# A change to a kernel

A Trainium2 kernel in Tile for eight cores. Each change is traced through the code before it is run; then its result is given, and at the end why.

## The reference

~~~python
import numpy as np
import jax
import jax.numpy as jnp
def _softmax(x, axis=-1):
    return jax.nn.softmax(x, axis=axis)
def _gelu(x):
    return jax.nn.gelu(x, approximate=True)
def _silu(x):
    return jax.nn.silu(x)
def _sigmoid(x):
    return jax.nn.sigmoid(x)
def _layernorm(x, axis=-1, eps=1e-05):
    m = jnp.mean(x, axis=axis, keepdims=True)
    v = jnp.var(x, axis=axis, keepdims=True)
    return (x - m) / jnp.sqrt(v + eps)
def _scatter_add(tgt, idx, src, axis=0):
    return tgt.at[idx].add(src)
def _segment_sum(src, seg, n):
    return jax.ops.segment_sum(src, seg, n)
kernel_name = 'mk_macaron_d1_jaxref_r8_fd63cd'
def setup_float32(seed: int=0):
    np.random.seed(seed)
    _w = jnp.asarray
    def _L0_attn_setup():
        import jax, jax.numpy as jnp
        import numpy as np
        B, N, D = (2, 256, 128)
        H, FD, HD = (16, 16, 64)
        ENC = 64
        EPS = 1e-12
        RD = 4.0
        RRD = 2.0
        R2 = float(np.sqrt(2.0))
        def taylor_exp(x):
            x2 = (x[..., :, None] * x[..., None, :]).reshape(*x.shape[:-1], FD * FD) / R2
            return jnp.concatenate([jnp.ones_like(x[..., :1]), x / RRD, x2 / RD], axis=-1)
        key = jax.random.key(0)
        ks = jax.random.split(key, 7)
        s = 1.0 / np.sqrt(D)
        x = jax.random.normal(ks[0], (B, N, D), dtype=jnp.float32)
        Wq = jax.random.normal(ks[1], (H * FD, D), dtype=jnp.float32) * s
        Wk = jax.random.normal(ks[2], (H * FD, D), dtype=jnp.float32) * s
        Wv = jax.random.normal(ks[3], (H * HD, D), dtype=jnp.float32) * s
        Wk_enc = jax.random.normal(ks[4], (H * FD, D), dtype=jnp.float32) * s
        Wv_enc = jax.random.normal(ks[5], (H * HD, D), dtype=jnp.float32) * s
        Wout = jax.random.normal(ks[6], (D, H * HD), dtype=jnp.float32) * s
        return {'x': x, 'Wq': Wq, 'Wk': Wk, 'Wv': Wv, 'Wk_enc': Wk_enc, 'Wv_enc': Wv_enc, 'Wout': Wout}
    _L0_attn_in = _L0_attn_setup()
    def _L0_ffn_setup():
        import jax, jax.numpy as jnp
        import numpy as np
        from math import ceil
        CAPACITY_FACTOR = 2.0
        MIN_CAPACITY = 4
        key = jax.random.key(0)
        ks = jax.random.split(key, 4)
        B, S, D, Di, E = (4, 256, 128, 512, 8)
        x = jax.random.normal(ks[0], (B, S, D), dtype=jnp.float32)
        Wr = jax.random.normal(ks[1], (D, E), dtype=jnp.float32) * D ** (-0.5)
        W1 = jax.random.normal(ks[2], (E, D, Di), dtype=jnp.float32) * D ** (-0.5)
        b1 = jnp.zeros((E, Di), dtype=jnp.float32)
        W2 = jax.random.normal(ks[3], (E, Di, D), dtype=jnp.float32) * Di ** (-0.5)
        b2 = jnp.zeros((E, D), dtype=jnp.float32)
        return {'x': x, 'Wr': Wr, 'W1': W1, 'b1': b1, 'W2': W2, 'b2': b2}
    _L0_ffn_in = _L0_ffn_setup()
    _d = {'L0_attn_x': _L0_attn_in['x'], 'L0_attn_Wq': _L0_attn_in['Wq'], 'L0_attn_Wk': _L0_attn_in['Wk'], 'L0_attn_Wv': _L0_attn_in['Wv'], 'L0_attn_Wk_enc': _L0_attn_in['Wk_enc'], 'L0_attn_Wv_enc': _L0_attn_in['Wv_enc'], 'L0_attn_Wout': _L0_attn_in['Wout'], 'L0_ffn_Wr': _L0_ffn_in['Wr'], 'L0_ffn_W1': _L0_ffn_in['W1'], 'L0_ffn_b1': _L0_ffn_in['b1'], 'L0_ffn_W2': _L0_ffn_in['W2'], 'L0_ffn_b2': _L0_ffn_in['b2']}
    _x0 = _d['L0_attn_x']
    _d['L0_attn_x'] = jax.random.normal(jax.random.fold_in(jax.random.key(0), 1), (16, 256, 128), dtype=_x0.dtype)
    del _x0
    return _d
def reference_float32(L0_attn_x, L0_attn_Wq, L0_attn_Wk, L0_attn_Wv, L0_attn_Wk_enc, L0_attn_Wv_enc, L0_attn_Wout, L0_ffn_Wr, L0_ffn_W1, L0_ffn_b1, L0_ffn_W2, L0_ffn_b2):
    def _L0_attn_ref(x, Wq, Wk, Wv, Wk_enc, Wv_enc, Wout):
        import jax, jax.numpy as jnp
        import numpy as np
        B, N, D = (2, 256, 128)
        H, FD, HD = (16, 16, 64)
        ENC = 64
        EPS = 1e-12
        RD = 4.0
        RRD = 2.0
        R2 = float(np.sqrt(2.0))
        def taylor_exp(x):
            x2 = (x[..., :, None] * x[..., None, :]).reshape(*x.shape[:-1], FD * FD) / R2
            return jnp.concatenate([jnp.ones_like(x[..., :1]), x / RRD, x2 / RD], axis=-1)
        b, n, _ = x.shape
        q = (x @ Wq.T).reshape(b, n, H, FD).transpose(0, 2, 1, 3)
        k = (x @ Wk.T).reshape(b, n, H, FD).transpose(0, 2, 1, 3)
        v = (x @ Wv.T).reshape(b, n, H, HD).transpose(0, 2, 1, 3)
        x_enc = x[:, :ENC]
        k_enc = (x_enc @ Wk_enc.T).reshape(b, ENC, H, FD).transpose(0, 2, 1, 3)
        v_enc = (x_enc @ Wv_enc.T).reshape(b, ENC, H, HD).transpose(0, 2, 1, 3)
        k_enc_f = taylor_exp(k_enc)
        q_f = taylor_exp(q)
        k_f = taylor_exp(k)
        A_qk = jnp.einsum('bhnd,bhmd->bhnm', q_f, k_f)
        A_qk = jnp.tril(A_qk)
        y1 = jnp.einsum('bhnm,bhme->bhne', A_qk, v)
        A_qk2 = jnp.einsum('bhnd,bhmd->bhnm', q_f, k_enc_f)
        y2 = jnp.einsum('bhnm,bhme->bhne', A_qk2, v_enc)
        k_state = k_enc_f.sum(axis=2, keepdims=True) + jnp.cumsum(k_f, axis=2)
        z = 1.0 / ((q_f * k_state).sum(axis=-1) + EPS)
        out = (y1 + y2) * z[..., None]
        out = out.transpose(0, 2, 1, 3).reshape(b, n, H * HD)
        return out @ Wout.T
    def _L0_ffn_ref(x, Wr, W1, b1, W2, b2):
        import jax, jax.numpy as jnp
        import numpy as np
        from math import ceil
        CAPACITY_FACTOR = 2.0
        MIN_CAPACITY = 4
        B, S, D = x.shape
        E = Wr.shape[1]
        N = B * S
        k = max(MIN_CAPACITY, ceil(N * CAPACITY_FACTOR / E))
        xt = x.reshape(N, D)
        scores = jax.nn.softmax(xt @ Wr, axis=-1)
        G, idx = jax.lax.top_k(scores.T, k)
        X_in = xt[idx]
        h = jax.nn.gelu(jnp.einsum('ekd,edh->ekh', X_in, W1) + b1[:, None, :], approximate=False)
        X_e = jnp.einsum('ekh,ehd->ekd', h, W2) + b2[:, None, :]
        contrib = (G[..., None] * X_e).reshape(E * k, D)
        out = jnp.zeros((N, D), dtype=x.dtype).at[idx.reshape(-1)].add(contrib)
        return out.reshape(B, S, D)
    x = L0_attn_x
    x = x + 0.5 * _L0_ffn_ref(_layernorm(x, axis=-1), L0_ffn_Wr, L0_ffn_W1, L0_ffn_b1, L0_ffn_W2, L0_ffn_b2)
    x = x + _L0_attn_ref(_layernorm(x, axis=-1), L0_attn_Wq, L0_attn_Wk, L0_attn_Wv, L0_attn_Wk_enc, L0_attn_Wv_enc, L0_attn_Wout)
    x = x + 0.5 * _L0_ffn_ref(_layernorm(x, axis=-1), L0_ffn_Wr, L0_ffn_W1, L0_ffn_b1, L0_ffn_W2, L0_ffn_b2)
    return x
_drawn_inputs = setup_float32
def setup_float32(seed=0):
    import zlib
    import numpy as np
    out = dict(_drawn_inputs(seed))
    spreads = {'L0_ffn_b1': (0.0, 0.1), 'L0_ffn_b2': (0.0, 0.1)}
    factors = {}
    for name, (base, spread) in spreads.items():
        noise = np.random.default_rng([zlib.crc32(name.encode()), seed]).standard_normal(out[name].shape)
        drawn = base * np.exp(spread * noise) if base else spread * noise
        out[name] = jnp.asarray(drawn.astype(out[name].dtype))
    for name, factor in factors.items():
        out[name] = (out[name] * factor).astype(out[name].dtype)
    return out
def setup_inputs():
    return {k: jnp.asarray(v).astype(jnp.bfloat16) for k, v in setup_float32(0).items()}
def reference(**inputs):
    out = reference_float32(**{k: v.astype(jnp.float32) for k, v in inputs.items()})
    return jax.tree.map(lambda v: v.astype(jnp.bfloat16), out)
~~~

## The kernel

This version passes the check below.

~~~python
from contextlib import nullcontext
import numpy as np
import ml_dtypes
import concourse.bass as bass
from concourse import mybir
from concourse.libnrt import ArmIdentity, PhysicalAddress, get_dma_mask_from_physical
F32 = mybir.dt.float32
BF16 = mybir.dt.bfloat16
F16 = mybir.dt.float16
ACTF = mybir.ActivationFunctionType
ALU = mybir.AluOpType
AX = mybir.AxisListType
GROUPS = [list(range(8))]
NT = 16
ROUNDS = 5
HP = 400
PH = 1
ACTX = (3,5,7,9,10)
CAP = 1024
VT0 = (0,0,1,0)
def input_shard_spec():
    c8 = ("core_a", "core_b", "hbm")
    return {"L0_attn_x": (c8, None, None), "L0_attn_Wq": (c8, None), "L0_attn_Wk": (c8, None), "L0_attn_Wk_enc": (c8, None),
            "L0_attn_Wv": (c8, None), "L0_attn_Wv_enc": (c8, None), "L0_attn_Wout": (None, c8)}
def _consts():
    bf = ml_dtypes.bfloat16
    p = np.arange(128)
    t = p % NT
    dif = np.eye(128)
    dif[127, :] -= 1.0
    cb = np.concatenate([np.eye(128), dif], 1).astype(np.float32).astype(bf)
    offs = [(t + 1) / 17.0 ** (r + 1) for r in range(ROUNDS)] + [0.0 * t]
    selt = (t[:, None] == np.arange(NT + 1)[None, :])
    upd = np.zeros((128, ROUNDS, NT + 1))
    for r in range(ROUNDS):
        upd[:, r, :NT] = -(17.0 ** -(r + 1))
        upd[:, r, NT] = NT * 17.0 ** -(r + 1) + offs[r + 1] - (offs[r] if r else 0.0)
    msk = np.stack([(p // 16) % 2 == 0, (p // 16) % 2 == 1], 1)
    cf = np.concatenate([np.eye(128), offs[0][:, None], msk, selt, upd.reshape(128, -1)], 1).astype(np.float32)
    return cb, cf
class Pump:
    def __init__(self):
        self.q = []
    def add(self, gen):
        self.q.append([gen, 0])
    def slot(self):
        for it in list(self.q):
            if it[1] > 0:
                it[1] -= 1
                continue
            try:
                n = next(it[0])
                it[1] = (n or 1) - 1
            except StopIteration:
                self.q.remove(it)
    def drain(self):
        while self.q:
            for it in self.q:
                it[1] = 0
            self.slot()
def kernel(tc, ins, outs):
    nc = tc.nc
    x_in = ins["L0_attn_x"]
    out = outs[0]
    V, S, G, T = nc.vector, nc.scalar, nc.gpsimd, nc.tensor
    with tc.sbuf_pool(name="cst", bufs=1) as cp, tc.sbuf_pool(name="wk", bufs=2) as wp, \
            tc.psum_pool(name="ps", bufs=2) as pp:
        def px_t(dt=F32, name="px"):
            return pp.tile([128, 512], dt, name=name, tag="px", bufs=2)
        def one(dt=F32, name="one"):
            return pp.tile([128, 512 if dt == F32 else 1024], dt, name=name, tag="one", bufs=2)
        def big(name="big"):
            return pp.tile([128, 512], F32, name=name, tag="big", bufs=3)
        def aux(dt=F32, name="aux"):
            return pp.tile([128, 512 if dt == F32 else 1024], dt, name=name, tag="aux", bufs=1)
        cb_, cf_ = _consts()
        xb = cp.tile([128, 4, 128], BF16, name="xb")
        nc.sync.dma_start(out=xb[:], in_=x_in[:, :, :].rearrange("b (c p) d -> p (b c) d", p=128))
        cb = cp.tile([128, 256], BF16, name="cb")
        S.dma_start(out=cb[:], in_=nc.inline_tensor(cb_, name="c_b")[:, :])
        wr = cp.tile([128, 8], BF16, name="wr")
        S.dma_start(out=wr[:], in_=ins["L0_ffn_Wr"][:, :])
        S.preload_act_table_set("gelu_and_others")
        cf = cp.tile(list(cf_.shape), F32, name="cf")
        nc.sync.dma_start(out=cf[:], in_=nc.inline_tensor(cf_, name="c_f")[:, :])
        w1 = cp.tile([128, 8, 512], BF16, name="w1")
        w1p = cp.tile([128, 8, 512], BF16, name="w1p")
        w2 = cp.tile([128, 8, 4, 128], BF16, name="w2")
        w1r = cp.tile([128, 6, 512], BF16, name="w1r")
        w1rs = ins["L0_ffn_W1"][:, 127:128, :].rearrange("e d h -> d e h").to_broadcast([128, 8, 512])
        w1s = ins["L0_ffn_W1"][:, :, :].rearrange("e d h -> d e h")
        w2s = ins["L0_ffn_W2"][:, :, :].rearrange("e (p c) d -> p e c d", c=4)
        nc.sync.dma_start(out=w1[:, 0:2], in_=w1s[:, 0:2])
        nc.sync.dma_start(out=w1p[127:128, :, :], in_=ins["L0_ffn_b1"][:, :])
        nc.sync.dma_start(out=w1[:, 2:4], in_=w1s[:, 2:4])
        wnat = cp.tile([128, 4, 128], BF16, name="wnat")
        for j, k in enumerate(("Wv", "Wv_enc", "Wout")):
            nc.sync.dma_start(out=wnat[:, j, :], in_=ins["L0_attn_" + k][:, :])
        for j, k in enumerate(("Wq", "Wk", "Wk_enc")):
            nc.sync.dma_start(out=wnat[32 * j:32 * j + 32, 3, :], in_=ins["L0_attn_" + k][:, :])
        nc.sync.dma_start(out=w2[:, 0:2], in_=w2s[:, 0:2])
        nc.sync.dma_start(out=w1r[:, 0:2], in_=w1rs[:, 2:4])
        nc.sync.dma_start(out=w1[:, 4:8], in_=w1s[:, 4:8])
        nc.sync.dma_start(out=w2[:, 2:4], in_=w2s[:, 2:4])
        nc.sync.dma_start(out=w1r[:, 2:6], in_=w1rs[:, 4:8])
        nc.sync.dma_start(out=w2[:, 4:8], in_=w2s[:, 4:8])
        identb, dif = cb[:, 0:128], cb[:, 128:256]
        identf = cf[:, 0:128]
        thr0 = cf[:, 128:129]
        mska = cf[:, 129:131]
        NU = ROUNDS * (NT + 1)
        warm = cp.tile([128, 512], BF16, name="warm")
        V.memset(warm[:], 1.0)
        nhalf = cp.tile([128, 4], F32, name="nhalf")
        V.memset(nhalf[:], -0.5)
        nones = cp.tile([128, 128], F32, name="nones")
        V.memset(nones[:], -1.0 / 128)
        hib = {}
        for f in (1, 2):
            for b in range(2):
                h = cp.tile([128, 2, 128], BF16, name="hi%d%d" % (f, b))
                G.memset(h[:, :, 127:128], 1.0)
                hib[f, b] = h
        gbp = [cp.tile([128, 128], BF16, name="gbp%d" % f) for f in range(2)]
        for f in range(2):
            G.memset(gbp[f][:], 0.0)
        def prep_w1(e, eng):
            p = px_t(name="pw")
            T.matmul(p[:], lhsT=dif, rhs=w1[:, e, :], start=True, stop=True)
            if eng is S:
                S.copy(w1p[0:127, e, :], p[0:127, :])
            else:
                V.tensor_copy(w1p[0:127, e, :], p[0:127, :])
        def sub_w1(e, ne):
            V.tensor_tensor(w1p[0:127, e:e + ne, :], w1[0:127, e:e + ne, :], w1r[0:127, e - 2:e - 2 + ne, :], ALU.subtract)
        def eng_last(eng):
            return [i for i in nc.cur_bb.bb.instructions if i.engine == eng][-1]
        def dve_last():
            return [i for i in nc.cur_bb.bb.instructions if i.engine == mybir.EngineType.DVE][-1]
        last = {}
        def stats(x, nm, b):
            st = wp.tile([128, 2, 6], F32, name=nm + "st", tag="st", bufs=2)
            mv = wp.tile([128, 2, 2], F32, name=nm + "mv", tag="mv", bufs=4)
            for k in range(2):
                V.bn_stats(st[:, k, :], x[:, 2 * b + k, :])
            for k in range(2):
                V.bn_aggr(mv[:, k, :], st[:, k, :])
            ve = wp.tile([128, 2], F32, name=nm + "ve", tag="ve", bufs=2)
            V.tensor_scalar(ve[:], mv[:, :, 1], 1e-5, None, ALU.add)
            rs = wp.tile([128, 2], F32, name=nm + "rs", tag="rs", bufs=4)
            last["pow"] = G.tensor_tensor(rs[:], ve[:], nhalf[:, 0:2], ALU.pow).ins
            return mv, rs
        def hi_of(x, nm, b, mv, rs, eng=None):
            hi = hib[1 if nm == "f1" else 2, b]
            for k in range(2):
                (eng or V).tensor_scalar(hi[:, k, 0:127], x[:, 2 * b + k, 0:127], mv[:, k, 0:1], rs[:, k:k + 1], ALU.subtract, ALU.mult)
            return hi
        def hi_T(hi, hiT, b):
            pt = one(BF16, name="pt")
            for k in range(2):
                T.transpose(pt[:, k * 128:(k + 1) * 128], hi[:, k, :], identb)
            V.tensor_copy(hiT[:, b * 256:(b + 1) * 256], pt[:, 0:256])
        def xhat1(x, nm, b, mv, rs, hiT):
            hi_T(hi_of(x, nm, b, mv, rs), hiT, b)
        wrc = cp.tile([128, 8], F32, name="wrc")
        def scores(nm, pl, b0, nb, rss, sc, scr):
            raw = pl.rearrange("p (b e) -> p b e", e=8)
            mx = wp.tile([128, nb], F32, name=nm + "mx", tag="mx", bufs=2)
            V.tensor_reduce(mx[:], raw, AX.X, ALU.max)
            lg = wp.tile([128, nb, 8], F32, name=nm + "lg", tag="lg", bufs=2)
            V.tensor_tensor(lg[:], raw, mx[:, :, None].to_broadcast([128, nb, 8]), ALU.subtract)
            for j, rs in enumerate(rss):
                V.tensor_tensor(lg[:, 2 * j:2 * j + 2], lg[:, 2 * j:2 * j + 2], rs[:, :, None].to_broadcast([128, 2, 8]), ALU.mult)
            th = wp.tile([128, nb, 8], F32, name=nm + "th", tag="th", bufs=2)
            S.activation(th[:], lg[:], ACTF.Tanh, scale=-0.5)
            V.tensor_scalar(th[:], th[:], 1.0, None, ALU.add)
            V.reciprocal(th[:], th[:])
            V.tensor_scalar(th[:], th[:], 2.0, -1.0, ALU.mult, ALU.add)
            sm = wp.tile([128, nb], F32, name=nm + "sm", tag="sm", bufs=2)
            V.tensor_reduce(sm[:], th[:], AX.X, ALU.add)
            V.reciprocal(sm[:], sm[:])
            for j in range(nb // 2):
                V.tensor_tensor(scr[:, b0 + 2 * j:b0 + 2 * j + 2], th[:, 2 * j:2 * j + 2, :, None].to_broadcast([128, 2, 8, NT]),
                                sm[:, 2 * j:2 * j + 2, None, None].to_broadcast([128, 2, 8, NT]), ALU.mult)
            V.tensor_tensor(sc[:, b0:b0 + nb, :], th[:],
                            sm[:, :, None].to_broadcast([128, nb, 8]), ALU.mult)
        def keyrep(nm, scr, kb, b):
            kT = one(name="kT")
            for k in range(2):
                T.transpose(kT[:, k * 128:(k + 1) * 128], scr[:, 2 * b + k].rearrange("p e t -> p (e t)"), identf)
            (S.copy if nm == "f2" and b == 0 else V.tensor_copy)(kb[:, b * 256:(b + 1) * 256], kT[:, 0:256])
        def pool_last():
            return [i for i in nc.cur_bb.bb.instructions if i.engine == mybir.EngineType.Pool][-1]
        def search(nm, sc, kb, gates, wait1, wait2):
            fi = 0 if nm == "f1" else 1
            if nm == "f1":
                yield 2
                with tc.issue_after([i for i in nc.cur_bb.bb.instructions if i.engine == mybir.EngineType.PE][-1]):
                    keyrep("f1", scr, kb1, 0)
                    keyrep("f1", scr, kb1, 1)
            vals = cp.tile([128, 512], F32, name=nm + "vals")
            with tc.collective(replica_groups=GROUPS, shared_outs=[vals[:]], sems=1) as cc:
                inc = cc.remote_dma_broadcast_einops(vals[:], kb[:], remote_sem=cc.sems[0],
                                                     rearrange="R (S t) n -> S (R t) n")
                cc.wait_inc(cc.sems[0], inc, acquire=[vals[:]])
            if nm == "f1":
                late_dmas()
                gather_weights()
            yield wait1
            upd = upds[fi]
            thr = thr0
            def count(thr):
                junk = wp.tile([128, 512], BF16, name=nm + "junk", tag="junk")
                cnt = wp.tile([128, 1], F16, name=nm + "cnt", tag="cnt")
                cnt_ins[0] = V.tensor_scalar(junk[:], vals[:], thr, None, ALU.is_ge, ALU.add, accum_out=cnt[:])
                return cnt
            cnt_ins = [None]
            n0 = len(nc.cur_bb.bb.instructions)
            with tc.issue_after(last["evac"]):
                cnt = count(thr)
            last["hold"] = [i for i in nc.cur_bb.bb.instructions[n0:] if i.engine == mybir.EngineType.DVE][0]
            if True:
                for r in range(ROUNDS):
                    pc = aux(name="pc")
                    yield 2 if r or nm == "f1" else 1
                    with tc.issue_after(eng_last(mybir.EngineType.PE)):
                        T.matmul(pc[:, 0:NT + 1], lhsT=cnt[:, 0:1].to_broadcast([128, 128]), rhs=selt[:], start=True, stop=True)
                    if nm == "f2" and r < PH:
                        last["pehold"] = eng_last(mybir.EngineType.PE)
                    if r:
                        V.tensor_tensor(upd[:, r, NT:NT + 1], thr, upd[:, r, NT:NT + 1], ALU.add)
                    jk = wp.tile([128, NT + 1], F32, name=nm + "jk", tag="jk")
                    thrt = wp.tile([128, 1], F32, name=nm + "thr", tag="thr", bufs=3)
                    V.scalar_tensor_tensor(jk[:], pc[:, 0:NT + 1], CAP - 0.5, upd[:, r, :], ALU.is_lt, ALU.mult, accum_out=thrt[:])
                    thr = thrt[:, 0:1]
                    if r + 1 < ROUNDS:
                        cnt = count(thr)
            lov = thrt
            trecv = wp.tile([128, 8, 1], F32, name=nm + "trecv", tag="trecv")
            with tc.collective(replica_groups=GROUPS, shared_outs=[trecv[:]], sems=1) as cc:
                inc = cc.remote_dma_broadcast_einops(trecv[:], lov[:], remote_sem=cc.sems[0],
                                                     repeat="R p f -> S p R f")
                cc.wait_inc(cc.sems[0], inc, acquire=[trecv[:]])
            yield wait2
            yield from hp(gating(nm, fi, trecv, sc, gates))
        def gating(nm, fi, trecv, sc, gates):
            g = wp.tile([128, 4, 8], F32, name=nm + "g", tag="g")
            with tc.issue_after(last["evac"]):
                V.tensor_tensor(g[:], sc[:], trecv[:].rearrange("p r f -> p f r").to_broadcast([128, 4, 8]), ALU.is_ge)
            gf = wp.tile([128, 4, 8], F32, name=nm + "gf", tag="gf")
            V.scalar_tensor_tensor(gf[:], g[:], 0.5, sc[:], ALU.mult, ALU.mult)
            gb = gbp[fi]
            last["hold"] = V.tensor_copy(gb[:, 0:32], gf[:].rearrange("p b e -> p (b e)")).ins
            yield 1
            pg = aux(BF16, name="pg")
            with tc.issue_after(eng_last(mybir.EngineType.PE)):
                T.transpose(pg[:, 0:128], gb[:], identb)
            last["pehold"] = eng_last(mybir.EngineType.PE)
            gates["gf"] = gf
            for b in range(2):
                dg = wp.tile([128, 16, 128], BF16, name=nm + "dg", tag="dg%d" % b, bufs=1)
                gv = gf[:, 2 * b:2 * b + 2, :].rearrange("p k e -> p (k e)")
                nv, na = (0, 8) if b else (8, 0)
                if nm == "f1":
                    nv, na = (0, 0) if b else (7, 0)
                G.affine_select(dg[:, nv:16 - na, :], gv[:, nv:16 - na, None].to_broadcast([128, 16 - nv - na, 128]), [[0, 16 - nv - na], [1, 128]],
                                ALU.is_equal, 0.0, base=0, channel_multiplier=-1)
                for j in range(16 - na, 16):
                    S.activation(dg[:, j, :], identb, ACTF.Copy, scale=gv[:, j:j + 1])
                for j in range(nv):
                    V.tensor_scalar(dg[:, j, :], identb, gv[:, j:j + 1], None, ALU.mult)
                    if b == 0 and j == (6 if nm == 'f1' else 2):
                        gT = wp.tile([128, 128], BF16, name=nm + "gT", tag="gT")
                        V.tensor_copy(gT[:], pg[:, 0:128])
                        gates["gT"] = gT
                yield 2
                gates["dg%d" % b] = dg
        def hp(gen):
            while True:
                with tc.high_priority(offset=HP):
                    try:
                        n = next(gen)
                    except StopIteration:
                        return
                yield n
        def combine(nm, b, gates, xes, x, x_out):
            while "dg%d" % b not in gates or len(xes[b]) < 8:
                yield 1
            pa = (aux if b else one)(name="pa")
            T.matmul(pa[:, 0:256], lhsT=gates["gT"][:], rhs=b2bd[:, b * 256:(b + 1) * 256],
                     start=True, stop=False, skip_group_check=True)
            dg = gates["dg%d" % b]
            for e in range(8):
                for k in range(2):
                    T.matmul(pa[:, k * 128:(k + 1) * 128], lhsT=dg[:, k * 8 + e, :], rhs=xes[b][e][:, k * 128:(k + 1) * 128],
                             start=False, stop=e == 7, skip_group_check=True)
            last["pehold"] = eng_last(mybir.EngineType.PE)
            last["hold"] = V.tensor_tensor(x_out[:, 2 * b:2 * b + 2, :].rearrange("p b d -> p (b d)"), pa[:, 0:256],
                                           x[:, 2 * b:2 * b + 2, :].rearrange("p b d -> p (b d)"), ALU.add).ins
        units = [(b, e) for b in range(2) for e in range(8)]
        def ffn_main(nm, hiT, xes, pump, hook=None, pre=None):
            ph = {}
            hs = {}
            def w1m(u):
                b, e = units[u]
                if hook:
                    hook(u)
                h = wp.tile([128, 4, 256], BF16, name=nm + "h", tag="h", bufs=3)
                hold = last.pop("pehold", None)
                for cc in range(2):
                    p = big()
                    for c in range(2):
                        with tc.issue_after(hold) if hold is not None else nullcontext():
                          T.matmul(p[:, c * 256:(c + 1) * 256], lhsT=w1p[:, e, 2 * cc + c::4], rhs=hiT[:, b * 256:(b + 1) * 256],
                                 start=True, stop=True)
                    S.activation(h[:, 2 * cc:2 * cc + 2].rearrange("p c t -> p (c t)"), p[:], ACTF.Gelu)
                hs[u] = h
            w1m(0)
            if pre:
                pre()
            for u in range(16):
                b, e = units[u]
                if u + 1 < 16:
                    w1m(u + 1)
                pump.slot()
                h = hs.pop(u)
                px = px_t()
                for k in range(2):
                    for c in range(4):
                        T.matmul(px[:, k * 128:(k + 1) * 128], lhsT=h[:, c, k * 128:(k + 1) * 128], rhs=w2[:, e, c, :],
                                 start=(c == 0), stop=(c == 3))
                xe = wp.tile([128, 256], BF16, name=nm + "xe", tag="xe", bufs=16)
                if nm == "f2" and u in ACTX:
                    S.copy(xe[:], px[:, 0:256])
                else:
                    with tc.issue_after(last["hold"]) if last.get("hold") is not None else nullcontext():
                        last["evac"] = V.tensor_copy(xe[:], px[:, 0:256]).ins
                    last["hold"] = None
                xes[b].append(xe)
                pump.slot()
        def zero(t, sl=None):
            ap = t[:].bitcast(F32)
            G.memset(ap, 0.0)
        b2bd = cp.tile([128, 512], BF16, name="b2bd")
        zero(b2bd)
        def late_dmas():
            with tc.issue_after(pool_last()):
                zero(qpt[1])
                for e in every:
                    G.memset(e[:].rearrange("p r d -> p (r d)").bitcast(F32), 0.0)
            for b in range(4):
                nc.sync.dma_start(out=b2bd[8 * b:8 * b + 8, b * 128:(b + 1) * 128], in_=ins["L0_ffn_b2"][:, :])
        every = [cp.tile([128, 8, 256], BF16, name="every%d" % b) for b in range(2)]
        vt = cp.tile([128, 4, 16, 65], BF16, name="vt")
        vbdt = cp.tile([128, 2080], BF16, name="vbd")
        vbd = vbdt[:].rearrange("p (b r s e) -> p b r s e", b=2, r=8, s=2)
        G.memset(vt[:, :, :, 64:65], 1.0)
        zero(vbdt)
        for s in range(2):
            G.memset(vbd[64 * s:64 * s + 64, :, :, s, 64:65], 1.0)
        x1 = cp.tile([128, 4, 128], F32, name="x1")
        x2 = cp.tile([128, 4, 128], F32, name="x2")
        x3 = cp.tile([128, 4, 128], BF16, name="x3")
        hiT1 = cp.tile([128, 512], BF16, name="hiT1")
        hiT2 = cp.tile([128, 512], BF16, name="hiT2")
        xT = cp.tile([128, 512], F32, name="xT")
        xTb = cp.tile([128, 512], BF16, name="xTb")
        wr3 = cp.tile([128, 3, 8], BF16, name="wr3")
        wrt = cp.tile([128, 8], F32, name="wrt")
        sc1 = cp.tile([128, 4, 8], F32, name="sc1")
        sc2 = cp.tile([128, 4, 8], F32, name="sc2")
        kb1 = cp.tile([128, 512], F32, name="kb1")
        scr = cp.tile([128, 4, 8, NT], F32, name="scr")
        kb2 = cp.tile([128, 512], F32, name="kb2")
        selt = cp.tile([128, NT + 1], F16, name="selt")
        upds = [cp.tile([128, ROUNDS, NT + 1], F32, name="upd%d" % f) for f in range(2)]
        wrf = cp.tile([128, 8], F32, name="wrf")
        def dummy(n):
            for _ in range(n):
                T.matmul(pwm[:, 0:512], lhsT=warm[:, 0:128], rhs=warm[:], start=True, stop=True)
        pwm = big(name="pwm")
        with tc.manual_schedule(engines={mybir.EngineType.PE, mybir.EngineType.DVE, mybir.EngineType.Activation}):
            dummy(6)
            st0 = stats(xb, "f1", 0)
            pt = one(BF16, name="ptx")
            for b in range(4):
                T.transpose(pt[:, b * 128:(b + 1) * 128], xb[:, b, :], identb)
            S.copy(xTb[:], pt[:, 0:512])
            V.tensor_copy(wrf[:], wr[:])
            st1 = stats(xb, "f1", 1)
            ps = one(name="pse")
            T.matmul(ps[:, 0:8], lhsT=nones[:], rhs=wrf[:], start=True, stop=True)
            prep_w1(0, S)
            V.tensor_tensor(wrc[:], ps[:, 0:8], wrf[:], ALU.add)
            V.tensor_copy(wr3[:, 0, :], wrc[:])
            V.tensor_tensor(wrt[:], wrc[:], wr3[:, 0, :], ALU.subtract)
            hi0 = hi_of(xb, "f1", 0, *st0)
            V.tensor_copy(wr3[:, 1, :], wrt[:])
            V.tensor_tensor(wr3[:, 2, :], wrt[:], wr3[:, 1, :], ALU.subtract)
            dummy(1)
            hi_T(hi0, hiT1, 0)
            pl = px_t(name="pl")
            for b in range(4):
                for j in range(3):
                    T.matmul(pl[:, b * 8:(b + 1) * 8], lhsT=xTb[:, b * 128:(b + 1) * 128], rhs=wr3[:, j, :], start=j == 0, stop=j == 2)
            prep_w1(1, S)
        with tc.issue_after(last["pow"]):
            G.tensor_copy(selt[:], cf[:, 131:132 + NT])
            for u in upds:
                G.tensor_copy(u[:].rearrange("p r j -> p (r j)"), cf[:, 132 + NT:132 + NT + NU])
        with tc.high_priority():
            scores("f1", pl[:, 0:32], 0, 4, [st0[1], st1[1]], sc1, scr)
        xhat1(xb, "f1", 1, *st1, hiT1)
        wmine = cp.tile([128, 480], BF16, name="wmine")
        wall = cp.tile([128, 8, 480], BF16, name="wall")
        wqk = cp.tile([128, 3, 256], BF16, name="wqk")
        def weights():
            yield 1
            p = one(BF16, name="pwt")
            for j in range(4):
                n = 96 if j == 3 else 128
                T.transpose(p[:, j * 128:j * 128 + n], wnat[0:n, j, :], identb[0:n, 0:n])
            V.tensor_copy(wmine[:], p[:, 0:480])
        def gather_weights():
            with tc.collective(replica_groups=GROUPS, shared_outs=[wall[:]], sems=1) as cc:
                inc = cc.remote_dma_broadcast_einops(wall[:], wmine[:], remote_sem=cc.sems[0], repeat="R p f -> S p R f")
                cc.wait_inc(cc.sems[0], inc, acquire=[wall[:]])
            G.tensor_copy(wqk[:].rearrange("p j (r c) -> p j r c", r=8), wall[:, :, 384:480].rearrange("p r (j c) -> p j r c", j=3))
        q3 = cp.tile([128, 2, 2, 3, 256], BF16, name="q3")
        qpt = [cp.tile([128, 6144], BF16, name="qpad%d" % b) for b in range(2)]
        qpad = [q[:].rearrange("p (g i s n) -> p g i s n", g=2, i=4, s=3) for q in qpt]
        with tc.issue_after(last["pow"]):
            zero(qpt[0])
        kT_ = cp.tile([128, 2, 2, 256], BF16, name="kT_")
        kez = cp.tile([128, 2, 2, 2, 64], BF16, name="kez")
        xaT = cp.tile([128, 512], BF16, name="xaT")
        x1p = cp.tile([128, 4, 128], F32, name="x1p")
        xt2s = {}
        def attn_in(b):
            mv, rs = stats(x1, "at", b)
            yield 2
            xa = wp.tile([128, 2, 128], BF16, name="xa", tag="hi", bufs=2)
            for k in range(2):
                V.tensor_scalar(xa[:, k, :], x1[:, 2 * b + k, :], mv[:, k, 0:1], rs[:, k:k + 1], ALU.subtract, ALU.mult)
            yield 1
            pt = one(BF16, name="pt")
            for k in range(2):
                T.transpose(pt[:, k * 128:(k + 1) * 128], xa[:, k, :], identb)
            xt = xaT[:, b * 256:(b + 1) * 256]
            V.tensor_copy(xt, pt[:, 0:256])
            xt2s[b] = xt2 = wp.tile([128, 2, 64], BF16, name="xt2", tag="xt2", bufs=2)
            V.tensor_copy(xt2[:], pt[:, None, 0:64].to_broadcast([128, 2, 64]))
            yield 1
            p = one(name="pq")
            for g in range(2):
                T.matmul(p[:, g * 256:(g + 1) * 256], lhsT=wqk[:, 0, g * 128:(g + 1) * 128], rhs=xt, start=True, stop=True)
            S.copy(q3[:, b, :, 2, :], p[:].rearrange("p (g n) -> p g n", g=2))
            p = one(name="pk_")
            for g in range(2):
                T.matmul(p[:, g * 256:(g + 1) * 256], lhsT=wqk[:, 1, g * 128:(g + 1) * 128], rhs=xt, start=True, stop=True)
            S.copy(kT_[:, b], p[:].rearrange("p (g n) -> p g n", g=2))
            p = one(name="pke")
            for g in range(2):
                T.matmul(p[:, g * 64:(g + 1) * 64], lhsT=wqk[:, 2, g * 128:(g + 1) * 128], rhs=xt[:, 0:64], start=True, stop=True)
            for s in range(2):
                S.activation(kez[:, b, :, s, :], p[:, 0:128].rearrange("p (g n) -> p g n", g=2), ACTF.Copy, scale=mska[:, s:s + 1])
            yield 1
            for s in range(2):
                V.tensor_scalar(q3[:, b, :, s, :], q3[:, b, :, 2, :], mska[:, s:s + 1], None, ALU.mult)
            for i in range(4):
                sl = slice(32 * i, 32 * i + 32)
                if b == 0:
                    dm = nc.sync.dma_start(out=qpad[b][sl, 1, i], in_=q3[sl, b, 1]).ins
                else:
                    dm = nc.sync.dma_start(out=qpad[b][sl, :, i], in_=q3[sl, b]).ins
            with tc.issue_after(dm):
                for n in range(2):
                    for c in range(2):
                        nc.sync.dma_start(out=x1p[64 * n:64 * n + 64, 2 * b + c, :], in_=x1[c::2, 2 * b + n, :])
        def attn_v(b):
            xt = xaT[:, b * 256:(b + 1) * 256]
            xt2 = xt2s[b]
            for hf in range(2):
                yield 1
                for k in range(2):
                    p = one(name="pv")
                    T.matmul(p[:], lhsT=xt[:, k * 128:(k + 1) * 128], rhs=wall[:, 4 * hf:4 * hf + 4, 0:128], start=True, stop=True)
                    f = S.copy if b or VT0[2 * hf + k] else V.tensor_copy
                    f(vt[:, 2 * b + k, hf * 8:hf * 8 + 8, 0:64], p[:].rearrange("p (h d) -> p h d", d=64))
                p = one(name="pve")
                T.matmul(p[:], lhsT=xt2[:].rearrange("p s n -> p (s n)"), rhs=wall[:, 4 * hf:4 * hf + 4, 128:256], start=True, stop=True)
                for s in range(2):
                    f = S.copy if s else V.tensor_copy
                    f(vbd[64 * s:64 * s + 64, b, hf * 4:hf * 4 + 4, s, 0:64],
                      p[64 * s:64 * s + 64, :].rearrange("p (r s e) -> p r s e", s=2, e=64)[:, :, s, :])
                vready.add((b, hf))
        ready, vready = set(), set()
        ynT = [cp.tile([128, 8, 2, 128], BF16, name="ynT%d" % b) for b in range(2)]
        def attn_S(b, pr):
            g, i = divmod(pr, 4)
            q, kk, ke = qpad[b][:, g, i], kT_[:, b, g], kez[:, b, g]
            if pr < 4 and b == 0:
                sl = slice(32 * i, 32 * i + 32)
                q, kk, ke = q3[sl, b, g], kT_[sl, b, g], kez[sl, b, g]
            P = wp.tile([128, 1024], BF16, name="P", tag="P", bufs=4)
            ps = big(name="psx")
            T.matmul(ps[:], lhsT=kk[:, 0:128], rhs=q[:, 0:2, :].rearrange("p s n -> p (s n)"), start=True, stop=True)
            S.activation(P[:, 0:512], ps[:], ACTF.Square, scale=0.25, bias=1.0)
            ps = big(name="psy")
            pv = ps[:].rearrange("p (s n) -> p s n", s=2)
            T.matmul(pv[:, :, 0:128], lhsT=kk[:, 128:256], rhs=q[:, 0:2, 128:256], start=True, stop=True)
            T.matmul(pv[:, :, 128:256], lhsT=ke.rearrange("p s n -> p (s n)"),
                     rhs=q[:, 2, :].rearrange("p (s n) -> p s n", s=2), start=True, stop=True)
            S.activation(P[:, 512:1024], ps[:], ACTF.Square, scale=0.25, bias=1.0)
            V.tensor_scalar(P[:], P[:], 1.0, None, ALU.add)
            dv = P[:].rearrange("p (j n) -> p j n", j=4)[:, :, 0:128]
            G.affine_select(dv, dv, [[0, 4], [1, 128]], ALU.is_ge, 0.0, base=0, channel_multiplier=-1)
            return P
        def attn_AV(b, pr, P):
            py = px_t(name="py")
            va = vt[:, 2 * b, 2 * pr:2 * pr + 2, :]
            vc = vt[:, 2 * b + 1, 2 * pr:2 * pr + 2, :]
            ve = vbd[:, b, pr].rearrange("p h e -> p (h e)")
            T.matmul(py[:, 0:130], lhsT=P[:, 640:768], rhs=ve, start=True, stop=False, skip_group_check=True)
            for s in range(2):
                T.matmul(py[:, s * 65:s * 65 + 65], lhsT=P[:, s * 256:s * 256 + 128], rhs=va[:, s, :], start=False, stop=s == 1,
                         skip_group_check=True)
            T.matmul(py[:, 130:260], lhsT=P[:, 896:1024], rhs=ve, start=True, stop=False, skip_group_check=True)
            for s in range(2):
                o = py[:, 130 + s * 65:195 + s * 65]
                T.matmul(o, lhsT=P[:, s * 256 + 128:s * 256 + 256], rhs=va[:, s, :], start=False, stop=False, skip_group_check=True)
                T.matmul(o, lhsT=P[:, 512 + s * 256:640 + s * 256], rhs=vc[:, s, :], start=False, stop=s == 1, skip_group_check=True)
            yv = py[:, 0:260].rearrange("p (h e) -> p h e", e=65)
            zz = wp.tile([128, 4], F32, name="zz", tag="zz")
            V.tensor_scalar(zz[:], yv[:, :, 64], 2e-12, None, ALU.add)
            V.reciprocal(zz[:], zz[:])
            yn = wp.tile([128, 4, 64], BF16, name="yn", tag="yn", bufs=3)
            V.tensor_tensor(yn[:], yv[:, :, 0:64], zz[:, :, None].to_broadcast([128, 4, 64]), ALU.mult)
            return yn
        pyts = {}
        def attn_T(b, pr, yn):
            if pr % 2 == 0:
                pyts[b] = aux(BF16, name="pyt")
            pyt = pyts[b]
            o = (pr % 2) * 256
            for n in range(2):
                T.transpose(pyt[:, o + n * 128:o + (n + 1) * 128], yn[:, 2 * n:2 * n + 2, :].rearrange("p h e -> p (h e)"), identb)
            if pr % 2:
                (S.copy if pr % 4 == 3 else V.tensor_copy)(ynT[b][:, pr - 1:pr + 1].rearrange("p r n t -> p (r n t)"), pyt[:, 0:512])
        def attn_out(b):
            po = one(name="po")
            for n in range(2):
                for pr in range(8):
                    T.matmul(po[:, n * 128:(n + 1) * 128], lhsT=ynT[b][:, pr].rearrange("p n t -> p (n t)")[:, n::2], rhs=wall[:, pr, 256:384], start=pr == 0, stop=pr == 7)
            V.tensor_tensor(x2[:, 2 * b:2 * b + 2, :].rearrange("p b d -> p (b d)"), po[:, 0:256],
                            x1p[:, 2 * b:2 * b + 2, :].rearrange("p b d -> p (b d)"), ALU.add)
        f2s = {}
        def ffn2_in(b):
            mv, rs = stats(x2, "f2", b)
            f2s[b] = rs
            pt = one(name="ptf")
            for k in range(2):
                T.transpose(pt[:, k * 128:(k + 1) * 128], x2[:, 2 * b + k, :], identf)
            S.copy(xT[:, b * 256:(b + 1) * 256], pt[:, 0:256])
            return mv, rs
        def ffn2_hi(b, mv, rs):
            hi = hi_of(x2, "f2", b, mv, rs)
            hi_T(hi, hiT2, b)
        def ffn2_key(b):
            pl = one(name="pl2")
            for k in range(2):
                T.matmul(pl[:, k * 8:(k + 1) * 8], lhsT=xT[:, (2 * b + k) * 128:(2 * b + k + 1) * 128], rhs=wrc[:], start=True, stop=True)
            scores("f2", pl[:, 0:16], 2 * b, 2, [f2s[b]], sc2, scr)
        pump = Pump()
        xes1 = [[], []]
        gates1 = {}
        def hook1(u):
            e = {0: 2, 1: 3, 3: 4, 4: 5, 5: 6, 6: 7}.get(u)
            if e:
                with tc.issue_after(dve_last()):
                    sub_w1(e, 1)
        def att_prep(b):
            cmb = combine("f1", b, gates1, xes1, xb, x1)
            yield from cmb if b else hp(cmb)
            yield from hp(attn_in(b))
            ready.add(b)
            yield 1
            yield from attn_v(b)
        pump.add(search("f1", sc1, kb1, gates1, 4, 4))
        pump.add(weights())
        pump.add(att_prep(0))
        pump.add(att_prep(1))
        ffn_main("f1", hiT1, xes1, pump, hook1)
        while 0 not in ready:
            pump.slot()
        seq = [(b, pr) for b in range(2) for pr in range(8)]
        Ps, yns = {}, {}
        def f2prep0():
            m0 = ffn2_in(0)
            yield 2
            with tc.issue_after(dve_last()):
                hi = hi_of(x2, "f2", 0, *m0)
            yield 1
            hi_T(hi, hiT2, 0)
        def step(t):
            if t < len(seq):
                b, pr = seq[t]
                while b not in ready:
                    pump.slot()
                with tc.high_priority(offset=HP) if t < 3 else nullcontext():
                    Ps[t] = attn_S(b, pr)
            if 0 <= t - 2 < len(seq):
                b, pr = seq[t - 2]
                while (b, pr // 4) not in vready:
                    pump.slot()
                yns[t - 2] = attn_AV(b, pr, Ps.pop(t - 2))
            if 0 <= t - 4 < len(seq):
                b, pr = seq[t - 4]
                attn_T(b, pr, yns.pop(t - 4))
                if (b, pr) == (0, 7):
                    attn_out(0)
                    pump.add(f2prep0())
        for t in range(len(seq)):
            step(t)
            pump.slot()
        pump.drain()
        m1 = hi = None
        xes2 = [[], []]
        gates2 = {}
        def tail():
            nonlocal m1, hi
            for t in range(len(seq), len(seq) + 4):
                step(t)
                if t == len(seq):
                    ffn2_key(0)
            attn_out(1)
            keyrep("f2", scr, kb2, 0)
            m1 = ffn2_in(1)
            ffn2_key(1)
            hi = hi_of(x2, "f2", 1, *m1)
            pump.add(f2bg())
            pump.add(hp(finish(0)))
        def f2bg():
            yield 6
            hi_T(hi, hiT2, 1)
            yield 5
            keyrep("f2", scr, kb2, 1)
            yield from search("f2", sc2, kb2, gates2, 4, 4)
        ov = out[:, :, :].rearrange("(r b) (p c) d -> p r b (c d)", p=128, b=2)
        def finish(b):
            yield from combine("f2", b, gates2, xes2, x2, x3)
        ffn_main("f2", hiT2, xes2, pump, pre=tail)
        pump.drain()
        pump.add(finish(1))
        pump.drain()
        phys = {}
        for k in range(128):
            phys[ArmIdentity(k, n=128).logical] = k
        with tc.collective(replica_groups=GROUPS, shared_outs=[e[:] for e in every], sems=2) as cc:
            for arm in tc.SwitchCoreId([mybir.EngineType.Pool], n=128):
                r = arm.logical % 8
                root = phys[arm.logical - r]
                pa_ = PhysicalAddress.from_phys(root)
                for b in range(2):
                    cc.remote_dma(every[b][:, r, :], x3[:, 2 * b:2 * b + 2, :].rearrange("p b d -> p (b d)"),
                                  remote_sem=cc.sems[b], pid=pa_.pnc, routing_id=pa_.rid,
                                  dma_engine_mask=get_dma_mask_from_physical(arm.pa.phys, root))
                if r == 0:
                    for b in range(2):
                        inc = sum(bin(get_dma_mask_from_physical(phys[arm.logical + q], root)).count("1") for q in range(8))
                        cc.wait_inc(cc.sems[b], inc, acquire=[every[b][:]])
        for b in range(2):
            nc.sync.dma_start(out=ov[:, :, b], in_=every[b][:])
~~~

## The check

Each version is built for the chip and then run in the instruction-level simulator with its race detector on. The run must end, and the outputs must be finite and agree with the reference within bounds. A version can fail by a data race, a semaphore race, a deadlock, NaN or inf, wrong values, a read of memory that it has not written, or a refusal by the build. The simulator fills memory that was never written with NaN and refuses most reads of bytes that still belong to an earlier tile. Tile gives a tile its slot at its first write; tiles of one tag take their slots in the order in which the code first writes them, while other ready work may be reordered; a deadlock over slots is found when the kernel is built.

## Change 1, to the kernel above

~~~diff
--- before.py
+++ after.py
@@ -15,7 +15,7 @@
 ROUNDS = 5
 HP = 400
 PH = 1
-ACTX = (3,5,7,9,10)
+ACTX = (3,5,7,9)
 CAP = 1024
 VT0 = (0,0,1,0)
 def input_shard_spec():
@@ -269,7 +269,7 @@
                     S.activation(dg[:, j, :], identb, ACTF.Copy, scale=gv[:, j:j + 1])
                 for j in range(nv):
                     V.tensor_scalar(dg[:, j, :], identb, gv[:, j:j + 1], None, ALU.mult)
-                    if b == 0 and j == (6 if nm == 'f1' else 2):
+                    if b == 0 and j == (6 if nm == 'f1' else 7):
                         gT = wp.tile([128, 128], BF16, name=nm + "gT", tag="gT")
                         V.tensor_copy(gT[:], pg[:, 0:128])
                         gates["gT"] = gT
@@ -287,13 +287,13 @@
             while "dg%d" % b not in gates or len(xes[b]) < 8:
                 yield 1
             pa = (aux if b else one)(name="pa")
-            T.matmul(pa[:, 0:256], lhsT=gates["gT"][:], rhs=b2bd[:, b * 256:(b + 1) * 256],
-                     start=True, stop=False, skip_group_check=True)
             dg = gates["dg%d" % b]
-            for e in range(8):
-                for k in range(2):
+            for k in range(2):
+                for e in range(8):
                     T.matmul(pa[:, k * 128:(k + 1) * 128], lhsT=dg[:, k * 8 + e, :], rhs=xes[b][e][:, k * 128:(k + 1) * 128],
-                             start=False, stop=e == 7, skip_group_check=True)
+                             start=e == 0, stop=False, skip_group_check=True)
+                T.matmul(pa[:, k * 128:(k + 1) * 128], lhsT=gates["gT"][:], rhs=b2bd[:, b * 256 + k * 128:b * 256 + (k + 1) * 128],
+                         start=False, stop=True, skip_group_check=True)
             last["pehold"] = eng_last(mybir.EngineType.PE)
             last["hold"] = V.tensor_tensor(x_out[:, 2 * b:2 * b + 2, :].rearrange("p b d -> p (b d)"), pa[:, 0:256],
                                            x[:, 2 * b:2 * b + 2, :].rearrange("p b d -> p (b d)"), ALU.add).ins
~~~

### Trace

1. Hunks in order.
 a. `ACTX = (3,5,7,9)`: unit 10 of the second FFN is evacuated by `V.tensor_copy` under the `last["hold"]` branch instead of `S.copy`. It touches tags `px` (2 slots) and `xe` (16 slots), plus `last["evac"]` and `last["hold"]`.
 b. `gating`: for f2 the `gT` copy moves from `j == 2` to `j == 7`. It touches `pg` (tag `aux`, one slot) and tag `gT` (2 slots).
 c. `combine`: the bias matmul goes from first to last and is cut into two 128-column halves. The loops swap to k outside, e inside. `start` is now on e=0 of each k, `stop` on the bias matmul. It touches one PSUM bank of `pa` (`one` for b=0, `aux` for b=1), `dg`, `gT`, `b2bd` and `pehold`.

2. Hunk a: run the slots of the second FFN.
 `tail` adds `f2bg` and `finish(0)` before the first `pump.slot()` of u=0, and each u has two slots. `f2bg` yields 6 at slot 1, so slot 7 (u=3, first) runs `hi_T`. Its yield of 5 leads to slot 12 (u=5, second), where `keyrep` and the key collective run. `wait1` = 4 leads to slot 16 (u=7, second), which traces the first `count` and sets `last["hold"]`.
 The next evacuation traced is u=8, which is not in `ACTX`. It takes the hold and writes `None`. At u=10 the hold is therefore already `None`, and the new DVE copy runs under `nullcontext()`.
 Later, rounds advance at slots 17, 19, 21, 23 and 25. `wait2` = 4 puts `gating` at slot 29 (u=14, first), where `last["evac"]` is the copy of u=13, with or without the change. The hold set there goes to u=14's own evacuation, traced before slot 30.

3. Is the copy at u=10 legal, and can it close a slot cycle? It reads `px[:, 0:256]` in fp32 PSUM and writes bf16 SBUF on the Vector engine, one PSUM input, as at the other units. Any edge it could carry points to an earlier-traced instruction. `px` of u=12 needs it to finish, and of the `px` tiles it needs only that of u=10, so the two `px` slots move on. `xes[b].append(xe)` still happens once per unit, so `len(xes[0])` is 8 after u=7 and `len(xes[1])` is 8 after u=15.

4. Hunk b: does the index occur? For f2, b=0, `nv, na = (0, 8) if b else (8, 0)` gives nv=8, so j runs 0..7 and `j == 7` is the last trip. For f1, nv is 7 and the trip is still 6. Hence `gates["gT"]` is set exactly once in each FFN.
 Before first use? The copy is traced ahead of `yield 2`, while `gates["dg0"] = dg` comes after that yield. `combine` spins on `"dg%d" % b not in gates`, so its lookup of `gates["gT"]` always follows. `finish(0)` gets past its spin at slot 32, and `gT` was traced in slot 30.

5. Does holding `pg` for longer starve `aux`? Its single slot is freed by the `gT` copy. The next `aux` tile written is `pa` of b=1, traced after slot 32, in `finish(1)`. Between slot 30 and that write no other `aux` tile is first written: `attn_T` finished in `tail`, and the last `pc` was read in round 4.
 The copy itself needs only `pg` and its place among the Vector instructions, and the `tensor_scalar` trips before it need only `gf` and `identb`. So `pa` waits for a copy that nothing later holds up. For f1 the position is unchanged, and `pa` follows `pg` there too.

6. Hunk c, indices. At b=0 the bias slices are k=0 → 0:128 and k=1 → 128:256. At b=1 they are 256:384 and 384:512. They join to the old `b * 256:(b + 1) * 256`. Shapes are lhsT [128,128] and rhs [128,128] in bf16, into 128 fp32 columns.
 `gT` has the gates in rows 0..31 and zeros below, because `gbp` is memset and only `gb[:, 0:32]` is written. `b2bd` is zeroed by `zero(b2bd)` and its four blocks filled by `late_dmas`. Both operands are wholly written. Bias row 8·(2b+k)+e meets the block at column (2b+k)·128, so the product lands on the right token block.

7. Hunk c, accumulation bits: does the second `start` damage the first half? By the Trainium skill's PSUM page, a `first_mm` matmul clears the has_written bits of the whole 2 KiB bank on the quadrants it writes, and leaves the data alone.
 In order, k=0, e=0 clears the bits and overwrites columns 0:128. Trips e=1..7 find the bits set and add, and the bias matmul adds and ends the half. Then k=1, e=0 clears the bank's bits and overwrites 128:256. Columns 0:128 keep their sum, and no matmul returns to them. Trips e=1..7 and the second bias add onto 128:256. With the old loop (e outside, k inside), two starts would have broken the sum; the swap to k outside is what makes them safe.

8. That argument needs the k=1 start to stay behind the k=0 bias matmul. Readiness differs: for f2, b=0, `dg[:, 8:16]` comes from `G.affine_select`, while `dg[:, 0:8]` and `gT` come from the Vector engine, with `gT` last. Could the scheduler put the k=1 group first, so that a start falls between two k=0 additions?
 Two TensorE writes to one bank of one tensor are kept in queue order by the bank-level dependency tracking, which is enough except across row tiles. All these matmuls have K=128 and M=128, a single row tile. The tensor-engine page of the Trainium skill adds that matmuls start and complete in program order. So the order of the text holds in the bank.
 The same dependence shows in `px` of `ffn_main`: k=1, c=0 needs only the first activation's half of `h`, whereas k=0, c=2 needs the second. The printed code thus already relies on this order with unequal readiness.

9. Reader side: `V.tensor_tensor(x_out..., pa[:, 0:256], ...)` reads columns written by both halves, so it waits for the last matmul, the k=1 bias. `skip_group_check=True` stays on every matmul, and each half now has one start and one stop.

10. `last["pehold"] = eng_last(PE)` now names the k=1 bias matmul. `w1m` issues its next matmuls after it. For f1, that matmul needs `gT`, `b2bd`, `dg` and `xes`, all traced before, and none of their producers waits on the later `w1m`. No cycle results. In f2, `w1m(15)` is traced at the start of u=14, ahead of slot 30, so the late `pehold` reaches nothing.

11. For b=1, `pa` is of tag `aux`, with one slot. Its first write and last read sit in one uninterrupted stretch of `combine`, so no half-open tile is left across a yield. In f1, `dg1` is all from `G.affine_select` (16 slices), fully written before the matmuls that read it. Numerically, only the fp32 summation order differs.

12. Weighing. No fault was found. The riskiest place is the second `start=e == 0` in a bank that holds the finished k=0 half. It is closed by `for k in range(2):` standing outside `for e in range(8):`, with the k=0 bias matmul before the second trip, together with the bank's TensorE order. The forecast is that the version passes; the residual doubt is the scheduler keeping that order.

Verdict before the run: it passes the check (chance of passing: 88 in 100).

### Result

The version passed the check.

## Why change 1 passed

A near version gave wrong values:

~~~text
AssertionError: relative error 7.141193e-02 > 2e-2
assert 0.07141193216730288 < 0.02
~~~

From that version to this one:

~~~diff
--- before.py
+++ after.py
@@ -289,10 +289,10 @@
             pa = (aux if b else one)(name="pa")
             dg = gates["dg%d" % b]
-            for e in range(8):
-                for k in range(2):
+            for k in range(2):
+                for e in range(8):
                     T.matmul(pa[:, k * 128:(k + 1) * 128], lhsT=dg[:, k * 8 + e, :], rhs=xes[b][e][:, k * 128:(k + 1) * 128],
                              start=e == 0, stop=False, skip_group_check=True)
-            T.matmul(pa[:, 0:256], lhsT=gates["gT"][:], rhs=b2bd[:, b * 256:(b + 1) * 256],
-                     start=False, stop=True, skip_group_check=True)
+                T.matmul(pa[:, k * 128:(k + 1) * 128], lhsT=gates["gT"][:], rhs=b2bd[:, b * 256 + k * 128:b * 256 + (k + 1) * 128],
+                         start=False, stop=True, skip_group_check=True)
             last["pehold"] = eng_last(mybir.EngineType.PE)
             last["hold"] = V.tensor_tensor(x_out[:, 2 * b:2 * b + 2, :].rearrange("p b d -> p (b d)"), pa[:, 0:256],
~~~

The risky place is `combine`, where `start=e == 0` now occurs twice in one PSUM bank: `pa[:, 0:128]` and `pa[:, 128:256]`. The rule comes from the Trainium skill's PSUM page: a starting matmul clears the has_written bits of the whole 2 KiB bank on the quadrants it writes, not the data, and a matmul without the flag overwrites where the bit is clear.

With `for k in range(2):` outside `for e in range(8):`, the first half gets its eight experts and its bias before the second start. The clear then meets a finished sum, and no matmul returns to those columns. The passing kernel before the change was protected by a single start, on the bias matmul over `pa[:, 0:256]`.

The near version had the same `start=e == 0` with e outside. There (k=0, e=0) writes, (k=1, e=0) clears the bank's bits, and (k=0, e=1) overwrites instead of adding. Expert 0's contribution is lost for every k=0 token block, in both of the core's batches and both FFNs. The rest accumulates, the bias included, so the output stays finite and wrong. That fits `relative error 7.141193e-02 > 2e-2`. The message names no instruction, but apart from the bias matmul, split by k, only the loop order differs.

The trace in hindsight. The forecast was right. Step 7 decided it: the second start clears bits over a finished half, and it already said that the e-outside order with two starts breaks the sum, which the near run bears out. Recounted: slots 7, 12, 16, 17 to 25, 29, 30 and 32 in steps 2 and 5; `nv` of 8 in step 4; the bias columns in step 6; all agree. Step 8's reliance on the scheduler keeping the k=0 bias matmul ahead of the k=1 start was the open doubt; the pass settles it for this build in the simulator. On a chip it is not run.

To carry over. When a change gives several column groups of one PSUM bank their own `start`, list the matmuls in issue order and check that no group already started still has a matmul to come after another group's start.
